# A change to a kernel

A Trainium2 kernel in raw Bass. Each change is traced through the code before it is run; then its result is given, and at the end why.

## The inputs

From the reference program:

~~~python
kernel_name = 'mk_cond_resid_d4_seqx_r4_c0a7e5'
~~~

The reference program's inputs, by name, type and shape:

~~~text
x: float32 [32, 64, 1024]
itok_B_0_23: int32 [32]
itok_B_0_7: int32 [32]
itok_B_0_31: int32 [32]
condB_scale: float32 [32]
itok_Bx4096x4096_0_255: int32 [32, 1024, 1024]
condB_wscale: float32 [32]
itok_Bx4096_0_255: int32 [32, 1024]
condB_bscale: float32 [32]
_lenS: int32 [32]
L0_cond_W: float32 [1024, 1024]
L0_cond_b: float32 [1024]
L0_cond_lora_As: float32 [32, 1024, 16]
L0_cond_lora_Bs: float32 [32, 16, 1024]
L1_cond_W: float32 [1024, 1024]
L1_cond_Wr: float32 [8, 1024]
L1_cond_A: float32 [8, 16, 1024]
L1_cond_B: float32 [8, 1024, 16]
L2_cond_weights: float32 [32, 64, 64]
L2_cond_biases: float32 [32, 1, 64]
L3_cond_weight: float32 [1024, 1024]
L3_cond_bias: float32 [1024]
~~~

## The kernel

This version passes the check below. Parts that the changes do not touch are left out, as marked.

~~~python
from contextlib import ExitStack
import concourse.bass as bass
from concourse import mybir
F32 = mybir.dt.float32
F32R = mybir.dt.float32r
I32 = mybir.dt.int32
U32 = mybir.dt.uint32
ALU = mybir.AluOpType
ACT = mybir.ActivationFunctionType
AX_X = mybir.AxisListType.X
ds = bass.ds
P = 128
BATCH, SEQ, D = 32, 64, 1024
T = BATCH * SEQ
KT = D // P
TT = T // P
GT = 256
NG = T // GT
GB = GT // SEQ
R = 16
NE = 8
ER = NE * R
AW = ER + NE
NB = 512
NQ = 32
HB = 4
HALF = HB * P
RING = 4
UP_Q = NQ * HB
# ... lines 30 to 35 left out
LANG_BIAS = 5.0
SCALING = 2.0
assert L0_Q + L1_UP * 2 * L1_QT == UP_Q and L0_Q + TT * (L1_QT + L3_QT) == 2 * UP_Q
def program(nc, x, scale, wscale, bscale, len_s, slot_id, lang_id, subj_id, wq, bq,
            W0, b0, lora_A, lora_B, W1, Wr, A1, B1, w2, bias2, W3, b3, y):
    w3_upper = nc.dram_tensor("w3_upper", (HALF, D), F32, kind="Internal").ap()
# ... lines 42 to 45 left out
    with ExitStack() as ctx:
        def sb(name, shape, dt=F32, where=ctx):
            return where.enter_context(nc.sbuf_tensor(name, shape, dt))
        def sem(name):
            return ctx.enter_context(nc.semaphore(name))
# ... lines 51 to 72 left out
        ps = ctx.enter_context(nc.psum_tensor("ps", [P, 8, NB], F32))
        def banks(b):
            return ps[:, b:b + 2, :].rearrange("p b n -> p (b n)")
        def tiles(b):
            return ps[:, b:b + 2, :].rearrange("p b (k n) -> p (b k) n", n=P)
# ... lines 78 to 87 left out
        def load_q(eng, block, expert, half):
            r0 = half * HALF + block * P
            eng.dma_start(ring[:, block, :], wq[ds(expert, 1), r0:r0 + P, :]
                          .rearrange("a p n -> p (a n)")).then_inc(ring_ld[block], 16)
        def stream_q(eng, it, per, n0, js, half):
            for j in js:
                eng.wait_ge(sum_done, it * per + (n0 + j + RING + 1))
                load_q(eng, j % RING, it * (per // RING) + (n0 - half * UP_Q + j + RING) // RING, half)
        def add_q(it, per, n0, js, half):
            for j in js:
                s = j % RING
                nc.vector.wait_ge(ring_ld[s], it * (4 * per) + 16 * ((n0 + j) // RING + 1))
                nc.vector.wait_ge(sum_done, it * per + (n0 + j + 1))
                expert = it * (per // RING) + (n0 - half * UP_Q + j) // RING
                nc.vector.scalar_tensor_tensor(
                    out=w3_sum[:, s, :], in0=ring[:, s, :], scalar=coef[:, ds(expert, 1)],
                    in1=w3_sum[:, s, :], op0=ALU.mult, op1=ALU.add).then_inc(sum_done, 1)
        class Prep:
            def __init__(self, name, rows, slots, strided=False):
                self.rows, self.slots, self.strided = rows, slots, strided
                self.ld = [sem(f"{name}_ld{d}") for d in range(slots)]
                self.ident = sem(f"{name}_ident")
                self.tp = sem(f"{name}_tp")
                self.hi = sem(f"{name}_hi")
                self.lo = sem(f"{name}_lo")
            def load(self, eng, i, src):
                part = slice(0, src.shape[0])
                eng.dma_start(self.rows[part, i % self.slots, :], src).then_inc(self.ld[i % self.slots], 16)
            def arrived(self, eng, i):
                eng.wait_ge(self.ld[i % self.slots], 16 * (i // self.slots + 1))
            def add_identity(self, eng, i, n):
                self.arrived(eng, i)
                diag = self.rows[:, i % self.slots, n * P:(n + 1) * P]
                nc.gpsimd.tensor_tensor(diag, diag, ident[:], ALU.add).then_inc(self.ident, 1)
            def transpose(self, i, pair):
                rows = self.rows[:, i % self.slots, :]
                for k in range(KT):
                    src = rows[:, k::KT] if self.strided else rows[:, k * P:(k + 1) * P]
                    last = nc.tensor.transpose(banks(2 * pair)[:, k * P:(k + 1) * P], src, ident[:])
                last.then_inc(self.tp, 1)
            def high(self, i, pair, c0, n=P):
                nc.scalar.wait_ge(self.tp, i + 1)
                nc.scalar.activation(w_hi[:, :, c0:c0 + n], tiles(2 * pair)[:, :, 0:n], ACT.Copy)\
                  .then_inc(self.hi, 1)
            def low(self, i, pair, c0, n=P):
                nc.vector.wait_ge(self.hi, i + 1)
                nc.vector.tensor_tensor(w_lo[:, :, c0:c0 + n], tiles(2 * pair)[:, :, 0:n],
                                        w_hi[:, :, c0:c0 + n].bitcast(F32), ALU.subtract).then_inc(self.lo, 1)
# ... lines 136 to 139 left out
        def split_x1_hi(it, d):
            if not (isinstance(it, int) and it == 0 and d == 0):
                nc.scalar.wait_ge(base_mm, it * 2 + d)
            nc.scalar.activation(x1_hi[:, d, :, :], act[:, :, ds(it * 2 * P + d * P, P)], ACT.Copy)\
              .then_inc(x1_hi_d, 1)
        def split_x1_lo(eng, it, d):
            eng.wait_ge(x1_hi_d, it * 2 + (d + 1))
            eng.tensor_tensor(x1_lo[:, d, :, :], act[:, :, ds(it * 2 * P + d * P, P)],
                              x1_hi[:, d, :, :].bitcast(F32), ALU.subtract).then_inc(x1_lo_d, 1)
        CUTS = (0, 388, 776, AW + D)
        PIECES = [(CUTS[i], CUTS[i + 1], max(CUTS[i], AW)) for i in range(3)]
        h1_mm = sem("h1_mm")
        h_own = sb("h_own", [P, GB, SEQ])
        hg = h_own[:].rearrange("p b s -> p (b s)")[:, 0:ER]
        logit = sb("logit", [P, NE], F32)
        top = sb("top", [P, NE], F32)
        top_i = sb("top_i", [P, NE], U32)
        top_f = sb("top_f", [P, 2], F32)
        gap = sb("gap", [P, 1], F32)
        e_gap = sb("e_gap", [P, 1], F32)
        e_sum = sb("e_sum", [P, 1], F32)
        g_w = sb("g_w", [P, 2], F32)
        g_one = sb("g_one", [P, 2, NE], F32)
        gate = sb("gate", [P, NE, 1], F32)
        gs = sem("gs")
        GS = 11
        gap_exp = sem("gap_exp")
        def exp_gap(it, d):
            nc.scalar.wait_ge(gs, it * (2 * GS) + (d * GS + 5))
            nc.scalar.activation(e_gap[:], gap[:], ACT.Exp).then_inc(gap_exp, 1)
        def gating(it, d, add):
            base = it * (2 * GS) + d * GS
            step = lambda n: nc.vector.wait_ge(gs, base + n)
            nc.vector.wait_ge(h1_mm, it * 2 + (d + 1))
            nc.vector.tensor_tensor(logit[:], ps[:, 3 * d, ER:AW],
                                    lang_bias[:, ds(it * 2 + d, 1), :].rearrange("p a e -> p (a e)"),
                                    ALU.add).then_inc(gs, 1)
            step(1)
            add(0)
            nc.vector.max(top[:], logit[:]).then_inc(gs, 1)
            step(2)
            add(1)
            nc.vector.max_index(top_i[:], top[:], logit[:]).then_inc(gs, 1)
            step(3)
            nc.vector.tensor_copy(top_f[:], top_i[:, 0:2]).then_inc(gs, 1)
            nc.vector.tensor_tensor(gap[:], top[:, 1:2], top[:, 0:1], ALU.subtract).then_inc(gs, 1)
            nc.vector.wait_ge(gap_exp, it * 2 + (d + 1))
            nc.vector.tensor_scalar(e_sum[:], e_gap[:], 1.0, None, ALU.add).then_inc(gs, 1)
            step(6)
            nc.vector.reciprocal(g_w[:, 0:1], e_sum[:]).then_inc(gs, 1)
            step(7)
            nc.vector.tensor_tensor(g_w[:, 1:2], g_w[:, 0:1], e_gap[:], ALU.mult).then_inc(gs, 1)
            step(8)
            for i in range(2):
                last = nc.vector.tensor_scalar(g_one[:, i, :], iota8[:], top_f[:, i:i + 1], g_w[:, i:i + 1],
                                               ALU.is_equal, ALU.mult)
            last.then_inc(gs, 1)
            step(9)
            nc.vector.tensor_tensor(gate[:, :, 0], g_one[:, 0, :], g_one[:, 1, :], ALU.add).then_inc(gs, 1)
            step(10)
            nc.vector.tensor_tensor(hg.rearrange("p (e r) -> p e r", e=NE),
                                    ps[:, 3 * d, 0:ER].rearrange("p (e r) -> p e r", e=NE),
                                    gate[:].to_broadcast([P, NE, R]), ALU.mult).then_inc(gs, 1)
        def l1_piece(d, i, ks=range(KT)):
            c0, c1, f = PIECES[i]
            xh, xl = x1_hi[:, d, :, :], x1_lo[:, d, :, :]
            for k in ks:
                for n, (a, b) in enumerate(((xh, w_hi), (xl, w_hi), (xh, w_lo))):
                    last = nc.tensor.matmul(ps[:, 3 * d + i, 0:c1 - c0], a[:, k, :], b[:, k, c0:c1],
                                            start=(k == 0 and n == 0),
                                            stop=(i == 0 and k == KT - 1 and n == 2))
            return last
        with ExitStack() as ph:
            A_raw = sb("A_raw", [P, GB, KT * R], F32, ph)
            xT_hi = x_hi[:].rearrange("p (k t) -> p k t", k=KT)
            xT_lo = x_lo[:].rearrange("p (k t) -> p k t", k=KT)
            A_hi = w_hi[:, :, 0:P]
            A_lo = w_lo[:, :, 0:P]
            B_st = sb("B_st", [P, D], F32R, ph)
            h_hi = sb("h_hi", [P, GT], F32R, ph)
            h_lo = sb("h_lo", [P, GT], F32R, ph)
            consts = h_own[:].rearrange("p b s -> p (b s)")
            scale_bc, wscale_bc, len_bc, len_f, lang_bc = (consts[:, n * NQ:(n + 1) * NQ] for n in range(5))
            len_bc, lang_bc = len_bc.bitcast(I32), lang_bc.bitcast(I32)
            lang_tt = sb("lang_tt", [P, TT, 1], F32, ph)
            same = sb("same", [P, 2 * GB], F32, ph)
            PAIRS = KT // 2
            HBANK = 6
            Y = [(4, 5, 7)[o % 3] for o in range(KT)]
            x_ld = [sem(f"x_ld{d}") for d in range(2)]
            A_ld, B_ld = sem("A_ld"), sem("B_ld")
            consts_ld, rows_ld = sem("consts_ld"), sem("rows_ld")
            len_d = sem("len_d")
            cst = sem("cst")
            dve_s = sem("dve_s")
            A_hi_d, A_lo_d, B_hi_d, B_lo_d = sem("A_hi_d"), sem("A_lo_d"), sem("B_hi_d"), sem("B_lo_d")
            xtp = sem("xtp")
            xhi_d, xlo_d = sem("xhi_d"), sem("xlo_d")
            x_used = sem("x_used")
            h_mm, h_own_d, h_hi_d, h_lo_d = sem("h_mm"), sem("h_own_d"), sem("h_hi_d"), sem("h_lo_d")
            w3_s0 = sem("w3_s0")
            y_mm = sem("y_mm")
            prep0 = Prep("w0", stage, RING, strided=True)
            PAIR0 = (2, 0, 1, 0, 1, 0, 1, 0)
            prep1 = Prep("w1", rows_in, 2)
            SEQ1 = ("A", 0, 1, 2, 3, 4, 5, 6, "R", 7, "B")
            PAIR1 = (0, 1, 0, 1, 0, 1, 0, 1, 3, 2, 3)
            ITEM_R, ITEM_B = SEQ1.index("R"), SEQ1.index("B")
            B1_raw = B_raw[:].rearrange("p (e j r) -> p e j r", e=NE, j=KT)
            b_by_j = rows_in[:, ITEM_B % 2, :].rearrange("p (j e r) -> p j e r", j=KT, e=NE)
            b1_ld, b_perm = sem("b1_ld"), sem("b_perm")
            LG = NG - 1
            ADDS1 = (3, 1, 2, 2, 2, 2, 2, 1, 1, 0)
            assert sum(ADDS1) == L0_QG + RING
            block = ph.enter_context(nc.Block())
            @block.sync
            def _(sp):
                def load_x(g):
                    for d in range(2):
                        sp.dma_start(rows_in[:, d, :], x_rows[ds(g * GT + d * P, P), :]).then_inc(x_ld[d], 16)
                def load_adapters(g):
                    for b in range(GB):
                        s = sp.value_load(slot_row[0:1, ds(g * GB + b, 1)], min_val=0, max_val=lora_A.shape[0] - 1)
                        sp.dma_start(A_raw[:, b, :], lora_A_v[ds(s, 1), :, :].rearrange("a p n -> p (a n)"))\
                          .then_inc(A_ld, 16)
                        for copy in range(2):
                            r0 = copy * GB * R + b * R
                            sp.dma_start(B_raw[r0:r0 + R, :], lora_B[ds(s, 1), :, :].rearrange("a r n -> (a r) n"))\
                              .then_inc(B_ld, 16)
                def load_w0(n):
                    if n >= RING:
                        sp.wait_ge(prep0.tp, n - RING + 1)
                    prep0.load(sp, n, W0[n * P:(n + 1) * P, :])
                load_x(0)
                for n in range(4):
                    load_w0(n)
                sp.wait_ge(rows_ld, 48)
                load_adapters(0)
                load_w0(4)
                load_w0(5)
                sp.dma_start(w3_sum[:], W3[0:HALF, :].rearrange("(b p) n -> p b n", p=P)).then_inc(w3_ld, 16)
                load_w0(6)
                load_w0(7)
                sp.wait_ge(xtp, PAIRS)
                load_x(1)
                sp.wait_ge(A_lo_d, 1)
                sp.wait_ge(B_lo_d, 1)
                load_adapters(1)
                for b in range(RING):
                    sp.wait_ge(prep0.tp, KT - RING + b + 1)
                    load_q(sp, b, 0, 0)
                stream_q(sp, 0, L0_QG, L0_N0, range(RING, 10), 0)
                sp.wait_ge(xtp, 2 * PAIRS)
                load_x(2)
                stream_q(sp, 0, L0_QG, L0_N0, range(10, L0_QG), 0)
                with sp.Fori(1, LG - 1) as g:
                    stream_q(sp, g, L0_QG, L0_N0, range(5), 0)
                    sp.wait_ge(A_lo_d, g + 1)
                    sp.wait_ge(B_lo_d, g + 1)
                    load_adapters(g + 1)
                    stream_q(sp, g, L0_QG, L0_N0, range(5, 10), 0)
                    sp.wait_ge(xtp, g * PAIRS + 2 * PAIRS)
                    load_x(g + 2)
                    stream_q(sp, g, L0_QG, L0_N0, range(10, L0_QG), 0)
                stream_q(sp, LG - 1, L0_QG, L0_N0, range(5), 0)
                sp.wait_ge(A_lo_d, LG)
                sp.wait_ge(B_lo_d, LG)
                load_adapters(LG)
                stream_q(sp, LG - 1, L0_QG, L0_N0, range(5, 10), 0)
                sp.wait_ge(xtp, NG * PAIRS)
                free_q = 0
                for i, what in enumerate(SEQ1):
                    if i >= 2:
                        sp.wait_ge(prep1.tp, i - 1)
                    if what == "A":
                        prep1.load(sp, i, A1.rearrange("e r n -> (e r) n"))
                    elif what == "R":
                        prep1.load(sp, i, Wr)
                    elif what != "B":
                        prep1.load(sp, i, W1[what * P:(what + 1) * P, :])
                    if i == 1:
                        stream_q(sp, LG - 1, L0_QG, L0_N0, range(10, L0_QG), 0)
                    if i >= 1:
                        more_q = min(ADDS1[i - 1], L0_QG + RING - free_q)
                        stream_q(sp, LG, L0_QG, L0_N0, range(free_q, free_q + more_q), 0)
                        free_q += more_q
                    if i == 1:
                        sp.wait_ge(B_lo_d, NG)
                        sp.dma_start(B1_raw.rearrange("p e j r -> p e (j r)"),
                                     B1.rearrange("e (p j) r -> p e (j r)", j=KT)).then_inc(b1_ld, 16)
            @block.gpsimd
            def _(pool):
                nc.gpsimd.memset(ident[:], 0.0).then_inc(cst, 1)
                pool.wait_ge(cst, 1)
                nc.gpsimd.affine_select(out=ident[:], in_=ident[:], compare_op=ALU.not_equal, fill=1.0, base=0,
                                        pattern=[[-1, P]], channel_multiplier=1).then_inc(cst, 1)
                for s, count in begin_with.items():
                    pool.sem_inc(s, count)
                nc.gpsimd.memset(same[:], SCALING).then_inc(cst, 1)
                pool.wait_ge(cst, 3)
                nc.gpsimd.affine_select(out=same[:], in_=same[:], compare_op=ALU.is_ge, fill=0.0, base=0,
                                        pattern=[[-R, 2 * GB]], channel_multiplier=1).then_inc(cst, 1)
                pool.wait_ge(cst, 4)
                nc.gpsimd.affine_select(out=same[:], in_=same[:], compare_op=ALU.is_ge, fill=0.0, base=R - 1,
                                        pattern=[[R, 2 * GB]], channel_multiplier=-1).then_inc(cst, 1)
                pool.wait_ge(cst, 5)
                nc.gpsimd.tensor_tensor(own[:, :, 0], same[:, 0:GB], same[:, GB:2 * GB], ALU.add).then_inc(cst, 1)
                nc.gpsimd.iota(iota8[:], pattern=[[1, NE]], base=0, channel_multiplier=0,
                               allow_small_or_imprecise_dtypes=True).then_inc(cst, 1)
                pool.wait_ge(rows_ld, 48)
                def split_A(g):
                    pool.wait_ge(A_hi_d, g + 1)
                    raw = A_raw[:].rearrange("p b (k r) -> p k b r", k=KT)
                    for copy in range(2):
                        cols = slice(copy * GB * R, (copy + 1) * GB * R)
                        hi = A_hi[:, :, cols].bitcast(F32).rearrange("p k (b r) -> p k b r", b=GB)
                        lo = A_lo[:, :, cols].rearrange("p k (b r) -> p k b r", b=GB)
                        last = nc.gpsimd.tensor_tensor(lo, raw, hi, ALU.subtract)
                    last.then_inc(A_lo_d, 1)
                def split_B(g):
                    pool.wait_ge(A_lo_d, g + 1)
                    pool.wait_ge(B_hi_d, g + 1)
                    low = slice(GB * R, P)
                    nc.gpsimd.tensor_tensor(B_st[low, :], B_raw[low, :], B_st[low, :].bitcast(F32),
                                            ALU.subtract).then_inc(B_lo_d, 1)
# ... lines 365 to 376 left out
                for i, what in enumerate(SEQ1):
                    if isinstance(what, int):
                        prep1.add_identity(pool, i, what)
            @block.scalar
            def _(act_e):
# ... lines 382 to 387 left out
                def split_A(g):
                    act_e.wait_ge(A_ld, g * (16 * GB) + 16 * GB)
                    raw = A_raw[:].rearrange("p b (k r) -> p k b r", k=KT)
                    for copy in range(2):
                        cols = slice(copy * GB * R, (copy + 1) * GB * R)
                        last = nc.scalar.activation(A_hi[:, :, cols].rearrange("p k (b r) -> p k b r", b=GB),
                                                    raw, ACT.Copy)
                    last.then_inc(A_hi_d, 1)
                def split_B(g):
                    act_e.wait_ge(B_ld, g * (32 * GB) + 32 * GB)
                    nc.scalar.activation(B_st[:], B_raw[:], ACT.Copy).then_inc(B_hi_d, 1)
                def split_x(g):
                    for j in range(PAIRS):
                        act_e.wait_ge(xtp, g * PAIRS + (j + 1))
                        if not (isinstance(g, int) and g == 0):
                            act_e.wait_ge(x_used, (g - 1) * PAIRS + (j + 1))
                        nc.scalar.activation(xT_hi[:, 2 * j:2 * j + 2, :].rearrange("p k t -> p (k t)"),
                                             ps[:, j, :], ACT.Copy).then_inc(xhi_d, 1)
                def out(g, o):
                    act_e.wait_ge(y_mm, g * KT + (o + 1))
                    nc.scalar.activation(act[:, o, ds(g * GT, GT)], ps[:, Y[o], 0:GT], ACT.Identity,
                                         bias=b0_col[:, o:o + 1]).then_inc(y_out, 1)
                def split_h(g):
                    act_e.wait_ge(h_own_d, g + 1)
                    nc.scalar.activation(h_hi[:], h_own[:].rearrange("p b s -> p (b s)"), ACT.Copy)\
                      .then_inc(h_hi_d, 1)
                def end_of_group(g):
                    out(g, 5)
                    split_A(g + 1)
                    out(g, 6)
                    split_x(g + 1)
                    out(g, KT - 1)
                    split_B(g + 1)
                def w0_high(n):
                    prep0.high(n, PAIR0[n], AW + n * P)
# ... lines 423 to 439 left out
                end_of_group(0)
                with act_e.Fori(1, LG) as g:
                    split_h(g)
                    for o in range(5):
                        out(g, o)
                    end_of_group(g)
                def w1_high(i):
                    if i == ITEM_R:
                        prep1.high(i, PAIR1[i], ER, NE)
                        act_e.wait_ge(b1_ld, 16)
                        nc.scalar.activation(b_by_j, B1_raw.rearrange("p e j r -> p j e r"), ACT.Copy)\
                          .then_inc(b_perm, 1)
                    elif i == ITEM_B:
                        act_e.wait_ge(prep1.tp, i + 1)
                        nc.scalar.activation(b1_hi[:].rearrange("q (p j) -> q j p", j=KT), tiles(2 * PAIR1[i]),
                                             ACT.Copy, scale=SCALING).then_inc(prep1.hi, 1)
                    else:
                        prep1.high(i, PAIR1[i], 0 if i == 0 else AW + SEQ1[i] * P)
                split_h(LG)
                w1_high(0)
                w1_high(1)
                out(LG, 0)
                out(LG, 1)
                for o in range(2, KT):
                    w1_high(o)
                    out(LG, o)
                act_e.wait_ge(y_out, 2 + KT)
                split_x1_hi(0, 0)
# ... lines 468 to 472 left out
            def _(pe):
                pe.wait_ge(cst, 2)
                def transpose_x(g):
                    for d in range(2):
                        pe.wait_ge(x_ld[d], g * 16 + 16)
                    for j in range(PAIRS):
                        for k in (2 * j, 2 * j + 1):
                            for d in range(2):
                                c = (k % 2) * GT + d * P
                                last = nc.tensor.transpose(ps[:, j, c:c + P], rows_in[:, d, k::KT], ident[:])
                        last.then_inc(xtp, 1)
                def adapters(g):
                    pe.wait_ge(A_lo_d, g + 1)
                    for k in range(KT):
                        if k % 2 == 0:
                            pe.wait_ge(xlo_d, g * PAIRS + (k // 2 + 1))
                        for n, (a, b) in enumerate(((A_hi, xT_hi), (A_lo, xT_hi), (A_hi, xT_lo))):
                            last = nc.tensor.matmul(ps[:, HBANK, 0:GT], a[:, k, :], b[:, k, :],
                                                    start=(k == 0 and n == 0), stop=(k == KT - 1 and n == 2))
                    last.then_inc(h_mm, 1)
                def base(g, o):
                    pe.wait_ge(y_out, g * KT + (o + 1 if o < 2 else o))
                    cols = slice(AW + o * P, AW + (o + 1) * P)
                    for k in range(KT):
                        for n, (a, b) in enumerate(((w_hi, xT_hi), (w_lo, xT_hi), (w_hi, xT_lo))):
                            last = nc.tensor.matmul(ps[:, Y[o], 0:GT], a[:, k, cols], b[:, k, :],
                                                    start=(k == 0 and n == 0), stop=False)
                        if o == KT - 1 and k % 2:
                            last.then_inc(x_used, 1)
                def lora(o):
                    cols = slice(o * P, (o + 1) * P)
                    nc.tensor.matmul(ps[:, Y[o], 0:GT], B_st[:, cols], h_hi[:], start=False, stop=False)
                    nc.tensor.matmul(ps[:, Y[o], 0:GT], B_st[:, cols], h_lo[:], start=False, stop=True)\
                      .then_inc(y_mm, 1)
                def wait_h(g):
                    pe.wait_ge(h_lo_d, g + 1)
                    pe.wait_ge(B_lo_d, g + 1)
                def w0_transpose(n):
                    pe.wait_ge(prep0.ident, n + 1)
                    if n in (1, 2):
                        pe.wait_ge(xlo_d, 2 * n)
                    elif n > 2:
                        pe.wait_ge(prep0.lo, n - 1)
                    prep0.transpose(n, PAIR0[n])
# ... lines 517 to 529 left out
                for o in range(2, KT):
# ... lines 531 to 535 left out
                    if o == 5:
                        pe.wait_ge(prep0.lo, KT)
                        transpose_x(1)
                with pe.Fori(1, LG) as g:
                    adapters(g)
                    base(g, 0)
# ... lines 542 to 550 left out
                def w1_transpose(i):
# ... lines 552 to 555 left out
                    elif pair >= 2:
                        pe.wait_ge(y_out, LG * KT + 2 + (6 if pair == 3 else KT))
                    if what == "R":
                        prep1.arrived(pe, i)
# ... lines 560 to 566 left out
                    elif what == "B":
                        pe.wait_ge(b_perm, 1)
                    else:
                        pe.wait_ge(prep1.ident, what + 1)
                    prep1.transpose(i, pair)
                adapters(LG)
                base(LG, 0)
                w1_transpose(0)
                base(LG, 1)
                w1_transpose(1)
                wait_h(LG)
                lora(0)
                lora(1)
                for o in range(2, KT):
                    w1_transpose(o)
                    base(LG, o)
                    lora(o)
                w1_transpose(ITEM_R)
                w1_transpose(ITEM_R + 1)
                pe.wait_ge(x1_lo_d, 1)
                pe.wait_ge(prep1.lo, ITEM_R + 1)
                l1_piece(0, 0).then_inc(h1_mm, 1)
                w1_transpose(ITEM_B)
                l1_piece(0, 1)
            @block.vector
            def _(dve):
                def split_x(g):
                    for j in range(PAIRS):
                        dve.wait_ge(xhi_d, g * PAIRS + (j + 1))
                        pair = slice(2 * j, 2 * j + 2)
                        nc.vector.tensor_tensor(xT_lo[:, pair, :].rearrange("p k t -> p (k t)"), ps[:, j, :],
                                                xT_hi[:, pair, :].bitcast(F32).rearrange("p k t -> p (k t)"),
                                                ALU.subtract).then_inc(xlo_d, 1)
                def own_h(g):
                    dve.wait_ge(h_mm, g + 1)
                    nc.vector.tensor_tensor(h_own[:], ps[:, HBANK, 0:GT].rearrange("p (b s) -> p b s", b=GB),
                                            own[:].to_broadcast([P, GB, SEQ]), ALU.mult).then_inc(h_own_d, 1)
                def low_h(g):
                    dve.wait_ge(h_hi_d, g + 1)
                    nc.vector.tensor_tensor(h_lo[:], h_own[:].rearrange("p b s -> p (b s)"), h_hi[:].bitcast(F32),
                                            ALU.subtract).then_inc(h_lo_d, 1)
                def add(g, a, b):
                    add_q(g, L0_QG, L0_N0, range(a, b), 0)
                def w0_low(n):
                    prep0.low(n, PAIR0[n], AW + n * P)
                split_x(0)
                for n in range(3):
                    w0_low(n)
                dve.wait_ge(consts_ld, 64)
                nc.vector.tensor_tensor(coef[:], scale_bc, wscale_bc, ALU.mult).then_inc(dve_s, 1)
                half = P // 2
                nc.vector.tensor_copy(lang_tt[0:half, :, 0], lang_bc[0:half, 0::2]).then_inc(dve_s, 1)
                nc.vector.tensor_copy(lang_tt[half:P, :, 0], lang_bc[half:P, 1::2]).then_inc(dve_s, 1)
                dve.wait_ge(len_d, 1)
                nc.vector.tensor_tensor(len_f, len_f, scale_bc, ALU.mult).then_inc(dve_s, 1)
                dve.wait_ge(dve_s, 4)
                nc.vector.reduce_sum(s0[:], len_f, AX_X).then_inc(dve_s, 1)
                w0_low(3)
                dve.wait_ge(cst, 7)
                dve.wait_ge(dve_s, 5)
                own_h(0)
                nc.vector.tensor_tensor(lang_bias[:], lang_tt[:].to_broadcast([P, TT, NE]),
                                        iota8[:].rearrange("p (a e) -> p a e", a=1).to_broadcast([P, TT, NE]),
                                        ALU.is_equal).then_inc(dve_s, 1)
                low_h(0)
                dve.wait_ge(dve_s, 6)
                nc.vector.tensor_scalar(lang_bias[:], lang_bias[:], LANG_BIAS, None, ALU.mult).then_inc(dve_s, 1)
                w0_low(4)
                w0_low(5)
                dve.wait_ge(w3_ld, 16)
                for b in range(HB):
                    nc.vector.tensor_scalar(w3_sum[:, b, :], w3_sum[:, b, :], s0[:, 0:1], None, ALU.add)\
                      .then_inc(w3_s0, 1)
                w0_low(6)
                dve.wait_ge(w3_s0, HB)
                add(0, RING, RING + 1)
                w0_low(7)
                add(0, RING + 1, 10)
                split_x(1)
                add(0, 10, L0_QG)
                with dve.Fori(1, LG) as g:
                    add(g, 0, 2)
                    own_h(g)
                    add(g, 2, 3)
                    low_h(g)
                    add(g, 3, 10)
                    split_x(g + 1)
                    add(g, 10, L0_QG)
                def w1_low(i):
                    if i == ITEM_R:
                        prep1.low(i, PAIR1[i], ER, NE)
                    elif i == ITEM_B:
                        dve.wait_ge(prep1.hi, i + 1)
                        perm = "q (p j) -> q j p"
                        nc.vector.scalar_tensor_tensor(
                            out=b1_lo[:].rearrange(perm, j=KT), in0=tiles(2 * PAIR1[i]), scalar=SCALING,
                            in1=b1_hi[:].bitcast(F32).rearrange(perm, j=KT),
                            op0=ALU.mult, op1=ALU.subtract).then_inc(prep1.lo, 1)
                    else:
                        prep1.low(i, PAIR1[i], 0 if i == 0 else AW + SEQ1[i] * P)
                add(LG, 0, 2)
                own_h(LG)
                add(LG, 2, ADDS1[0])
                low_h(LG)
                added = ADDS1[0]
                for i in range(KT):
                    w1_low(i)
                    add(LG, added, added + ADDS1[i + 1])
                    added += ADDS1[i + 1]
                split_x1_lo(dve, 0, 0)
                for i in (ITEM_R, ITEM_R + 1):
                    w1_low(i)
                gating(0, 0, lambda j: None)
                w1_low(ITEM_B)
        with ExitStack() as l1:
            w2_bd = sb("w2_bd", [P, 2, P], F32, l1)
            bias_bc = sb("bias_bc", [P, 2, 1, P], F32, l1)
            hg_hi = sb("hg_hi", [P, P], F32R, l1)
            hg_lo = sb("hg_lo", [P, P], F32R, l1)
            OUT2 = 6
            hgt, y1_mm, l2_mm = (sem(n) for n in ("hgt", "y1_mm", "l2_mm"))
            hg_hi_d, hg_lo_d = sem("hg_hi_d"), sem("hg_lo_d")
            prep3 = Prep("w3", stage, RING)
            w2_zero, w2_ld = sem("w2_zero"), [sem(f"w2_ld{d}") for d in range(2)]
            w2_d = sem("w2_d")
            block = l1.enter_context(nc.Block())
            @block.sync
            def _(sp):
                per, n0 = 2 * L1_QT, L0_Q
                last = TT // 2 - 1
                with sp.Fori(0, L1_UP - 1) as it:
                    stream_q(sp, it, per, n0, range(per), 0)
                stream_q(sp, L1_UP - 1, per, n0, range(per - RING), 0)
                for b in range(HB):
                    sp.wait_ge(sum_done, UP_Q + b + 1)
                    sp.dma_start(w3_upper[b * P:(b + 1) * P, :], w3_sum[:, b, :]).then_inc(up_st[b], 16)
                    stream_q(sp, L1_UP - 1, per, n0, [per - RING + b], 1)
                with sp.Fori(L1_UP, last) as it:
                    stream_q(sp, it, per, n0, range(per), 1)
                stream_q(sp, last, per, n0, range(per - RING), 1)
                for b in range(HB):
                    sp.wait_ge(up_st[b], 16)
                    sp.wait_ge(sum_done, L0_Q + TT * L1_QT + b + 1)
                    prep3.load(sp, b, w3_upper[b * P:(b + 1) * P, :])
            @block.gpsimd
            def _(pool):
                def load(it, d):
                    for c in range(2):
                        s = pool.value_load(subj_row[0:1, ds(it * 4 + (2 * d + c), 1)], min_val=0,
                                            max_val=w2.shape[0] - 1)
                        part = slice(c * SEQ, (c + 1) * SEQ)
                        pool.dma_start(w2_bd[part, d, part], w2[ds(s, 1), :, :].rearrange("a c n -> (a c) n"))\
                            .then_inc(w2_ld[d], 16)
                        pool.dma_start(bias_bc[:, d, 0, part],
                                       bias2[ds(s, 1), :, :].rearrange("a b n -> (a b) n").to_broadcast([P, SEQ]))\
                            .then_inc(w2_ld[d], 16)
                def tile(it, d):
                    pool.wait_ge(w2_ld[d], it * 64 + 64)
                    nc.gpsimd.tensor_tensor(w2_bd[:, d, :], w2_bd[:, d, :], ident[:], ALU.add).then_inc(w2_d, 1)
                def reload(it, d):
                    pool.wait_ge(x3_out, it * 2 + d)
                    load(it, d)
                nc.gpsimd.memset(w2_bd[:], 0.0).then_inc(w2_zero, 1)
                pool.wait_ge(w2_zero, 1)
                load(0, 0)
                load(0, 1)
                split_x1_lo(pool, 0, 1)
                tile(0, 0)
                tile(0, 1)
                split_x1_lo(pool, 1, 0)
                last = TT // 2 - 1
                with pool.Fori(1, last) as it:
                    reload(it, 0)
                    split_x1_lo(pool, it, 1)
                    tile(it, 0)
                    reload(it, 1)
                    split_x1_lo(pool, it + 1, 0)
                    tile(it, 1)
                reload(last, 0)
                split_x1_lo(pool, last, 1)
                tile(last, 0)
                reload(last, 1)
                tile(last, 1)
            @block.scalar
            def _(act_e):
                def tile(it, d, nxt):
                    n1 = d + 1
                    if nxt:
                        split_x1_hi(*nxt)
                    if not (isinstance(it, int) and it == 0 and d == 0):
                        exp_gap(it, d)
                    act_e.wait_ge(hgt, it * 2 + n1)
                    nc.scalar.activation(hg_hi[:], ps[:, OUT2, 0:P], ACT.Copy).then_inc(hg_hi_d, 1)
                    act_e.wait_ge(y1_mm, it * 2 + n1)
                    for i, (c0, c1, f) in enumerate(PIECES):
                        piece = nc.scalar.activation(x2[:, f - AW:c1 - AW], ps[:, 3 * d + i, f - c0:c1 - c0], ACT.Copy)
                    piece.then_inc(x2_d, 1)
                tile(0, 0, (0, 1))
                tile(0, 1, (1, 0))
                with act_e.Fori(1, TT // 2 - 1) as it:
                    tile(it, 0, (it, 1))
                    tile(it, 1, (it + 1, 0))
                tile(TT // 2 - 1, 0, (TT // 2 - 1, 1))
                tile(TT // 2 - 1, 1, None)
            @block.tensor
            def _(pe):
                def l2(it, d):
                    n1 = d + 1
                    pe.wait_ge(x2_d, it * 2 + (n1 + 2))
                    pe.wait_ge(w2_d, it * 2 + n1)
                    pe.wait_ge(x3_out, it * 2 + n1)
                    for k in range(KT):
                        cols = slice(k * P, (k + 1) * P)
                        last = nc.tensor.matmul(banks(OUT2)[:, cols], x2[:, cols], w2_bd[:, d, :],
                                                start=True, stop=True)
                    last.then_inc(l2_mm, 1)
                def tile(it, d, prev):
                    n1 = d + 1
                    first_tile = isinstance(it, int) and it == 0 and d == 0
                    if not first_tile:
                        pe.wait_ge(x1_lo_d, it * 2 + n1)
                        pe.wait_ge(x2_d, it * 2 + n1)
                        l1_piece(d, 0).then_inc(h1_mm, 1)
                        l1_piece(d, 1)
                    if prev:
                        l2(*prev)
                    l1_piece(d, 2, range(6))
                    pe.wait_ge(gs, it * (2 * GS) + (d + 1) * GS)
                    pe.wait_ge(x3_out, it * 2 + n1)
                    nc.tensor.transpose(ps[:, OUT2, 0:P], hg, ident[:]).then_inc(hgt, 1)
                    last = l1_piece(d, 2, range(6, KT))
                    last.then_inc(base_mm, 1)
                    pe.wait_ge(hg_lo_d, it * 2 + n1)
                    for i, (c0, c1, f) in enumerate(PIECES):
                        for n, (a, b) in enumerate(((hg_hi, b1_hi), (hg_lo, b1_hi), (hg_hi, b1_lo))):
                            last = nc.tensor.matmul(ps[:, 3 * d + i, f - c0:c1 - c0], a[:], b[:, f - AW:c1 - AW],
                                                    start=False, stop=(n == 2), skip_group_check=(i == 0))
                    last.then_inc(y1_mm, 1)
                tile(0, 0, None)
                tile(0, 1, (0, 0))
                with pe.Fori(1, TT // 2) as it:
                    tile(it, 0, (it - 1, 1))
                    tile(it, 1, (it, 0))
                l2(TT // 2 - 1, 1)
            @block.vector
            def _(dve):
                def out_x3(it, d):
                    dve.wait_ge(l2_mm, it * 2 + (d + 1))
                    nc.vector.tensor_tensor(act[:, :, ds(it * 2 * P + d * P, P)], tiles(OUT2),
                                            bias_bc[:, d, :, :].to_broadcast([P, KT, P]), ALU.add).then_inc(x3_out, 1)
                def tile(it, d, prev, half):
                    def add(a, b):
                        if isinstance(it, int) and it == L1_UP:
                            begin = [j for j in range(d * L1_QT + a, d * L1_QT + b) if j < HB]
                            for j in begin:
                                dve.wait_ge(ring_ld[j], 16 * (UP_Q // RING + 1))
                                dve.wait_ge(up_st[j], 16)
                                nc.vector.tensor_scalar(w3_sum[:, j, :], ring[:, j, :], coef[:, 0:1], None, ALU.mult)\
                                  .then_inc(sum_done, 1)
                            a += len(begin)
                        add_q(it, 2 * L1_QT, L0_Q, range(d * L1_QT + a, d * L1_QT + b), half)
                    if isinstance(it, int) and it == 0 and d == 0:
                        add(0, 5)
                    else:
                        add(0, 3)
                        gating(it, d, lambda j: add(3 + j, 4 + j))
                    if prev:
                        out_x3(*prev)
                    add(5, 6)
                    dve.wait_ge(hg_hi_d, it * 2 + (d + 1))
                    nc.vector.tensor_tensor(hg_lo[:], ps[:, OUT2, 0:P], hg_hi[:].bitcast(F32), ALU.subtract)\
                      .then_inc(hg_lo_d, 1)
                    add(6, 8)
                def pair(it, half):
                    tile(it, 0, (it - 1, 1), half)
                    tile(it, 1, (it, 0), half)
                tile(0, 0, None, 0)
                tile(0, 1, (0, 0), 0)
                with dve.Fori(1, L1_UP) as it:
                    pair(it, 0)
                pair(L1_UP, 1)
                with dve.Fori(L1_UP + 1, TT // 2) as it:
                    pair(it, 1)
                out_x3(TT // 2 - 1, 1)
        with ExitStack() as l3:
            b3_bc = B_raw
            x3_hi, x3_lo = x1_hi, x1_lo
            y_sb = sb("y_sb", [P, 2, NB], F32, l3)
            low_rows = rows_in
            bq_i = low_rows[0:NQ, 0, :].bitcast(I32)
            bq_f = y_sb[0:NQ, :, :].rearrange("p a n -> p (a n)")
            sc_col = sb("sc_col", [NQ, 2], F32, l3)
            cb = sb("cb", [NQ, 1], F32, l3)
            cb_bc = sb("cb_bc", [NQ, P], F32, l3)
            ones = sb("ones", [NQ, P], F32, l3)
            b3_ld, b3_s, b3_mm, bq_cv, b3_out = (sem(n) for n in ("b3_ld", "b3_s", "b3_mm", "bq_cv", "b3_out"))
            x3_hi_d, x3_lo_d, y3_mm = sem("x3_hi_d"), sem("x3_lo_d"), sem("y3_mm")
            y3_st = [sem(f"y3_st{d}") for d in range(2)]
            low_ld, low_w = sem("low_ld"), sem("low_w")
            low_id, low_tp, low_hi, low_lo = (sem(n) for n in ("low_id", "low_tp", "low_hi", "low_lo"))
            PER, N0 = 2 * L3_QT, L0_Q + TT * L1_QT
            ITS = TT // 2
            LOW_BANKS = (2, 4, 6, 2)
            block = l3.enter_context(nc.Block())
            @block.sync
            def _(sp):
                def store(it, d, half):
                    sp.wait_ge(y3_out, it * 2 + (half * TT + d + 3))
                    sp.dma_start(y_rows[ds(it * 2 * P + d * P, P), half * NB:(half + 1) * NB], y_sb[:, d, :])\
                      .then_inc(y3_st[d], 16)
                sp.dma_start(sc_col[:, 0:1], scale.rearrange("(n a) -> n a", a=1)).then_inc(b3_ld, 16)
                sp.dma_start(sc_col[:, 1:2], bscale.rearrange("(n a) -> n a", a=1)).then_inc(b3_ld, 16)
                sp.dma_start(bq_i, bq).then_inc(b3_ld, 16)
                sp.dma_start(b3_bc[:], row(b3).to_broadcast([P, D])).then_inc(b3_ld, 16)
                for b in range(HB):
                    sp.wait_ge(prep3.tp, b + 1)
                    load_q(sp, b, (N0 - UP_Q) // RING, 1)
                sp.wait_ge(bq_cv, 1)
                for pair in range(2):
                    if pair:
                        sp.wait_ge(low_w, 2)
                    r0 = HALF + pair * 2 * P
                    sp.dma_start(low_rows[:], W3[r0:r0 + 2 * P, :].rearrange("(b p) n -> p b n", p=P))\
                      .then_inc(low_ld, 16)
                with sp.Fori(0, ITS - 1) as it:
                    for d in range(2):
                        stream_q(sp, it, PER, N0, range(d * L3_QT, (d + 1) * L3_QT), 1)
                        store(it, d, 0)
                for d in range(2):
                    store(ITS - 1, d, 0)
                with sp.Fori(0, ITS) as it:
                    for d in range(2):
                        store(it, d, 1)
                for d in range(2):
                    sp.wait_ge(y3_st[d], 2 * 16 * ITS)
            @block.gpsimd
            def _(pool):
                for b in range(HB):
                    prep3.add_identity(pool, b, b)
                for b in range(HB):
                    pool.wait_ge(sum_done, 2 * UP_Q + RING - HB + b + 1)
                    diag = w3_sum[:, b, (HB + b) * P:(HB + b + 1) * P]
                    nc.gpsimd.tensor_tensor(diag, diag, ident[:], ALU.add).then_inc(low_id, 1)
            @block.scalar
            def _(act_e):
                def split(it, d, half):
                    if not (isinstance(it, int) and it == 0 and half == 0):
                        act_e.wait_ge(y3_mm, it * 2 + (half * TT + d - 1))
                    nc.scalar.activation(x3_hi[:, d, :, :], act[:, :, ds(it * 2 * P + d * P, P)], ACT.Copy)\
                      .then_inc(x3_hi_d, 1)
                for b in range(HB):
                    prep3.high(b, b, AW + b * P)
                split(0, 0, 0)
                act_e.wait_ge(b3_ld, 64)
                nc.scalar.activation(bq_f, bq_i, ACT.Copy).then_inc(bq_cv, 1)
                split(0, 1, 0)
                with act_e.Fori(1, ITS) as it:
                    for d in range(2):
                        split(it, d, 0)
                for d in range(2):
                    split(0, d, 1)
                for b in range(HB):
                    act_e.wait_ge(low_tp, b + 1)
                    o = AW + (HB + b) * P
                    nc.scalar.activation(w_hi[:, :, o:o + P], tiles(LOW_BANKS[b]), ACT.Copy)\
                      .then_inc(low_hi, 1)
                with act_e.Fori(1, ITS) as it:
                    for d in range(2):
                        split(it, d, 1)
            @block.tensor
            def _(pe):
                def half_of_l3(half):
                    with pe.Fori(0, ITS) as it:
                        for d in range(2):
                            pe.wait_ge(x3_lo_d, it * 2 + (half * TT + d + 1))
                            pe.wait_ge(y3_out, it * 2 + (half * TT + d + 1))
                            xh, xl = x3_hi[:, d, :, :], x3_lo[:, d, :, :]
                            cols = slice(AW + half * NB, AW + (half + 1) * NB)
                            for k in range(KT):
                                for n, (a, b) in enumerate(((xh, w_hi), (xl, w_hi), (xh, w_lo))):
                                    last = nc.tensor.matmul(ps[:, d, :], a[:, k, :], b[:, k, cols],
                                                            start=(k == 0 and n == 0), stop=(k == KT - 1 and n == 2))
                            last.then_inc(y3_mm, 1)
                for b in range(HB):
# ... lines 951 to 971 left out
            def _(dve):
                def split(it, d, half):
                    dve.wait_ge(x3_hi_d, it * 2 + (half * TT + d + 1))
                    nc.vector.tensor_tensor(x3_lo[:, d, :, :], act[:, :, ds(it * 2 * P + d * P, P)],
                                            x3_hi[:, d, :, :].bitcast(F32), ALU.subtract).then_inc(x3_lo_d, 1)
                def out(it, d, half):
                    dve.wait_ge(y3_mm, it * 2 + (half * TT + d + 1))
                    if not (isinstance(it, int) and it == 0 and half == 0):
                        dve.wait_ge(y3_st[d], it * 16 + 16 * half * ITS)
                    nc.vector.tensor_tensor(y_sb[:, d, :], ps[:, d, :], b3_bc[:, half * NB:(half + 1) * NB],
                                            ALU.add).then_inc(y3_out, 1)
                def tile(it, d, nxt, low=()):
                    split(*nxt)
                    if low:
                        dve.wait_ge(low_ld, 16 * (low[0] // 2 + 1))
                        for b in low:
                            dve.wait_ge(sum_done, N0 + RING + it * PER + d * L3_QT)
                            nc.vector.scalar_tensor_tensor(
                                out=w3_sum[:, b, :], in0=low_rows[:, b % 2, :], scalar=s0[:, 0:1],
                                in1=w3_sum[:, b, :], op0=ALU.add, op1=ALU.add).then_inc(low_w, 1)
                        dve.wait_ge(low_w, low[-1] + 1)
                    add_q(it, PER, N0, range(d * L3_QT, (d + 1) * L3_QT), 1)
                    out(it, d, 0)
# ... lines 995 to 1006 left out
                LAST = ITS - 1
# ... lines 1008 to 1029 left out
_INS = ["x", "condB_scale", "condB_wscale", "condB_bscale", "_lenS", "itok_B_0_23", "itok_B_0_7",
# ... lines 1031 to 1033 left out
def kernel(**inputs):
# ... lines 1035 to 1039 left out
    for name in _INS:
        a = np.ascontiguousarray(inputs[name])
        arrays[f"in_{name}"] = a
        args.append(nc.dram_tensor(f"in_{name}", a.shape, mybir.dt.from_np(a.dtype), kind="ExternalInput").ap())
    args.append(nc.dram_tensor("out", (BATCH, SEQ, D), F32, kind="ExternalOutput").ap())
# ... lines 1045 to 1047 left out
~~~

## The check

Each version is built for the chip and then run in the instruction-level simulator with its race detector on. The run must end, and the outputs must be finite and agree with the reference within bounds. A version can fail by a data race, a semaphore race, a deadlock, NaN or inf, wrong values, a read of memory that it has not written, or a refusal by the build. The simulator fills memory that was never written with NaN and refuses most reads of bytes that still belong to an earlier tile.

## Change 1, to the kernel above

~~~diff
--- before.py
+++ after.py
@@ -249,7 +249,7 @@
             b_by_j = rows_in[:, ITEM_B % 2, :].rearrange("p (j e r) -> p j e r", j=KT, e=NE)
             b1_ld, b_perm = sem("b1_ld"), sem("b_perm")
             LG = NG - 1
-            ADDS1 = (3, 1, 2, 2, 2, 2, 2, 1, 1, 0)
+            ADDS1 = (1, 1, 1, 2, 2, 2, 2, 2, 3, 0)
             assert sum(ADDS1) == L0_QG + RING
             block = ph.enter_context(nc.Block())
             @block.sync
@@ -664,9 +664,8 @@
                             op0=ALU.mult, op1=ALU.subtract).then_inc(prep1.lo, 1)
                     else:
                         prep1.low(i, PAIR1[i], 0 if i == 0 else AW + SEQ1[i] * P)
-                add(LG, 0, 2)
+                add(LG, 0, ADDS1[0])
                 own_h(LG)
-                add(LG, 2, ADDS1[0])
                 low_h(LG)
                 added = ADDS1[0]
                 for i in range(KT):
@@ -729,8 +728,8 @@
                 nc.gpsimd.memset(w2_bd[:], 0.0).then_inc(w2_zero, 1)
                 pool.wait_ge(w2_zero, 1)
                 load(0, 0)
+                split_x1_lo(pool, 0, 1)
                 load(0, 1)
-                split_x1_lo(pool, 0, 1)
                 tile(0, 0)
                 tile(0, 1)
                 split_x1_lo(pool, 1, 0)
@@ -825,18 +824,20 @@
                                   .then_inc(sum_done, 1)
                             a += len(begin)
                         add_q(it, 2 * L1_QT, L0_Q, range(d * L1_QT + a, d * L1_QT + b), half)
-                    if isinstance(it, int) and it == 0 and d == 0:
-                        add(0, 5)
+                    first = isinstance(it, int) and it == 0 and d == 0
+                    if first:
+                        add(0, 2)
                     else:
                         add(0, 3)
                         gating(it, d, lambda j: add(3 + j, 4 + j))
                     if prev:
                         out_x3(*prev)
-                    add(5, 6)
+                    if not first:
+                        add(5, 6)
                     dve.wait_ge(hg_hi_d, it * 2 + (d + 1))
                     nc.vector.tensor_tensor(hg_lo[:], ps[:, OUT2, 0:P], hg_hi[:].bitcast(F32), ALU.subtract)\
                       .then_inc(hg_lo_d, 1)
-                    add(6, 8)
+                    add(2 if first else 6, 8)
                 def pair(it, half):
                     tile(it, 0, (it - 1, 1), half)
                     tile(it, 1, (it, 0), half)
~~~

### Trace

**Step 1. The hunks.**
- `ADDS1` is redistributed. It drives `stream_q` on sync and `add_q` on vector in the last L0 group, and touches `sum_done`, `ring_ld`, `ring` and `w3_sum`.
- Vector prologue of group LG: `add(LG, 0, ADDS1[0])` now precedes `own_h`, and the add between `own_h` and `low_h` is gone.
- L1 gpsimd: `split_x1_lo(pool, 0, 1)` moves ahead of `load(0, 1)`. It touches `x1_hi_d`, `x1_lo_d`, `w2_bd`, `bias_bc` and `w2_ld[1]`.
- L1 vector, tile (0,0): adds 0..4, 5, 6..7 become 0..1, then `hg_lo`, then 2..7. It touches `hg_hi_d`, `hg_lo_d` and PSUM bank 6.

**Step 2. Constants.** Old sum: 3+1+2+2+2+2+2+1+1+0 = 16. New sum: 1+1+1+2+2+2+2+2+3+0 = 16. The assert holds, so `L0_QG` = 12.

Group 0 adds begin at j = 4 with a ring count of 16, so `L0_N0` = -4. An add waits for `n0 + j + 1` and must find the add of j-4 complete. A stream waits for `n0 + j + 5` and must find add j complete. Both fit if `sum_done` starts at 4. That value comes from `begin_with`, whose contents are left out, but the change does not touch it.

**Step 3. Does the new pacing deadlock sync against vector?** The running totals of `ADDS1` are 1, 2, 3, 5, 7, 9, 11, 13, 16, 16. Sync step i loads item i, then streams up to the total of index i-1. Vector, after `w1_low(i)`, adds up to the total of index i+1. Add j in LG needs the load from stream j-4.

First trips:
- Step 0 loads item 0. Step 1 loads item 1 with no `prep1.tp` wait, streams j = 10, 11 of LG-1 (filling slots for LG adds 2 and 3), then streams LG j = 0, which waits for add 0.
- Vector performs add 0 first; its data is from LG-1 stream 8, issued earlier. No later work blocks it.
- Step 2 waits `prep1.tp` ≥ 1, loads item 2, and streams j = 1 after add 1. Add 1 follows `w1_low(0)`, which needs only item 0.
- Step 3 loads item 3 and streams j = 2, after add 2, which follows `w1_low(1)`.

Middle:
- `w1_low(2)` is followed by adds 3, 4. Add 4 needs stream 0, from step 1.
- Step 4 loads item 4, then streams 3, 4.
- `w1_low(3)` precedes adds 5, 6, which need streams 1, 2 from steps 2 and 3.
- `w1_low(4)` precedes adds 7, 8, which need streams 3, 4. Step 5 loads item 5 and streams 5, 6 after `w1_low(3)`'s adds.
- `w1_low(5)` precedes adds 9, 10, which need streams 5, 6.
- `w1_low(6)` precedes adds 11, 12, which need streams 7, 8 from step 6.

Last:
- `w1_low(7)` precedes adds 13, 14, 15, which need streams 9, 10, 11. Step 7 issues 9 and 10; step 8 issues 11 and 12.
- Step 8 waits `prep1.tp` ≥ 7 and, for stream 11, add 11. Both come before add 15.
- Step 9 waits `prep1.tp` ≥ 8, loads W1 block 7, then streams 13..15 after adds 13..15. `w1_low(7)` needs only item 7, loaded at step 7.
- Step 10 streams nothing, as `min(0, ...)` is 0.

Every required load is issued in an earlier position of the chain. The middle lines of `w1_transpose` are left out and unchanged; vector's `w1_low` order and the item order are unchanged too.

**Step 4. Is any ring block overwritten early, or skipped?** `stream_q` waits for the add of its own j before `load_q` reuses the slot. Each ring semaphore has one load in flight, since the next load follows the add that waited for the previous one. That meets the Trainium skill's warning on DMA engines about two transfers in flight that share one semaphore, where the later one can fill the count waited for. Streams still end at j = 15. With it = 7, stream 12 loads expert 21+3 = 24; the first L1 add has n0 = 96, expert 24. The handoff is intact.

**Step 5. Does bringing `own_h` and `low_h` together expose a read of `h_own`?** The vector page of the Trainium skill warns that its pipeline drain does not make a same-engine read after write safe. `low_h` begins with `dve.wait_ge(h_hi_d, g + 1)`. ACT raises that only after `act_e.wait_ge(h_own_d, g + 1)`, which `own_h` increments on completion. The write is ordered through two semaphores; the removed add carried no wait that anyone else needed. The old contents of `h_lo` were read by `lora` of LG-1, before `adapters(LG)` in TensorE order, and `own_h` waits `h_mm`. PE's `wait_h(LG)` is reached without depending on any add now.

**Step 6. Is the B1 load early?** With fewer streams in step 1, sync reaches it sooner. `sp.wait_ge(B_lo_d, NG)` still stands in front of it. `split_B` on gpsimd increments that after `B_hi_d`, so both readers of `B_raw` have finished. PE reads `B_st`, other memory.

**Step 7. The gpsimd move.** `split_x1_lo` waits `x1_hi_d` ≥ 2. The first count is from L0, the second from ACT's `split_x1_hi(0, 1)`, the first thing in `tile(0, 0, (0, 1))`. That waits `base_mm` ≥ 1. Either `begin_with` covers this, or PE's tile (0,0) supplies it; does that tile need gpsimd? With `prev` None it runs no `l2`, needs `gs` ≥ 11 from the earlier `gating(0, 0)`, and `x3_out` ≥ 1, which vector cannot have produced yet and so must be pre-counted. No `w2_d` wait lies before `base_mm`. There is no cycle in either case.

`load(0, 1)` still follows `w2_zero`, and `tile(0, 1)` waits `w2_ld[1]` ≥ 64. The split touches `x1_lo` slot 1 and `act`, disjoint from `w2_bd` and `bias_bc`; its operands are all SBUF, legal for gpsimd. The `x1_lo_d` count of 1 came from the previous block, so 2 is unambiguous.

**Step 8. The first L1 vector tile.** Adds 0..1, then 2..7: eight, none twice, none lost. `add` special-cases `it == L1_UP`; L0 makes 96 adds, and 96 + 16·L1_UP = 128 gives 2, so it = 0 is ordinary. For a loop value `first` is False, and the other tiles trace as before.

Can waiting on `hg_hi_d` after two adds stall? ACT needs `hgt`, PE needs `gs` and `x3_out`, none needing adds 2..7. Sync blocks on stream 2 meanwhile, but supplies nothing else in this block. `hg_lo` reads bank 6 after ACT's read completed, so the PSUM page's bank collision is avoided; PE writes bank 2 in `l1_piece(0, 2)` and does not return to bank 6 before waiting `hg_lo_d` and, in `l2`, later counts. Tile (0,1)'s gating rewrites `hg` after vector has passed `hg_hi_d` ≥ 1, hence after the transpose.

**Step 9. Weighing.** No fault found. The riskiest access is add 15 of group LG reading ring slot 3, filled by stream 11; `nc.vector.wait_ge(ring_ld[s], ...)` closes it, and step 8 of sync issues that load before anything that depends on add 15. The remaining doubt is in left-out lines. The forecast is a pass.

Verdict before the run: it passes the check (chance of passing: 92 in 100).

### Result

The version passed the check.

## Why change 1 passed

A near version deadlocked:

~~~text
DeadlockException: Deadlock detected!
simulate(): machine quiescent with 5 timeline(s) still parked — deadlock:
  Core 0: SP waits for DVE, DVE waits for PL, PL waits for SP.
  The program has branches, so an instruction said to be still to come may never run.
  Core 0: SP is stuck at I-591 (DMACopy, kernel.py:90): sum_done (Sem104) is 97 and must be >= 98. DVE I-3384 (TensorScalarPtr, kernel.py:102) would add 1, but comes 3 instructions after I-2314, where DVE is stuck; 79 more instructions would add to it.
[cut]
~~~

From that version to this one:

~~~diff
--- before.py
+++ after.py
@@ -250,5 +250,5 @@
             b1_ld, b_perm = sem("b1_ld"), sem("b_perm")
             LG = NG - 1
-            ADDS1 = (1, 0, 1, 1, 2, 2, 2, 2, 2, 3)
+            ADDS1 = (1, 1, 1, 2, 2, 2, 2, 2, 3, 0)
             assert sum(ADDS1) == L0_QG + RING
             block = ph.enter_context(nc.Block())
~~~

The most fragile place is that vector and sync read `ADDS1` differently. Vector adds `ADDS1[0]`, then `ADDS1[i + 1]` for `i in range(KT)`: indices 0 to 8. Sync uses `ADDS1[i - 1]` up to i = 10: indices 0 to 9. `assert sum(ADDS1) == L0_QG + RING` covers all ten, so it does not prove that vector issues 16 adds.

The rule comes from the code: index 9 must be 0. In `(1, 1, 1, 2, 2, 2, 2, 2, 3, 0)` it is; vector's nine entries sum to 16, and adds 13 to 15 follow `w1_low(7)`.

The near tuple ends in 3. Vector stops at 13 adds, giving `sum_done` 4 + 8 + 72 + 13 = 97, the message's value (4 is the preset inferred from the waits). At i = 10 sync issues stream 13, which waits 84 + (-4 + 13 + 4 + 1) = 98: "is 97 and must be >= 98". The next DVE add is beyond where DVE is stuck. That DVE, PL and SP meet at the end of this block is likely; the message does not name it.

Both assignments pass the assert. The simulator pass settles nothing about a chip.

The trace in hindsight. The forecast was right. Step 3 decided it: vector reaches "up to the total of index i+1", adds 13 to 15 follow `w1_low(7)`, and sync's step 10 streams nothing. It did not say that a nonzero index 9 would strand sync, the near version's fault.

Step 5 is false in "reached without depending on any add now": `adapters(LG)` waits `xlo_d` from `split_x(g + 1)`, queued after `add(g, 3, 10)` at g = LG - 1. Nor can `wait_h(LG)` pass before add 0, since `low_h(LG)` follows it. Both are harmless.

Step 8 is false in "supplies nothing else in this block": sync also stores `w3_upper`, which raises the `up_st` counts that vector waits for at it = `L1_UP`, and loads for `prep3`. Both come long after tile (0, 0), so the verdict stands.

Steps 2 and 7 leaned on unprinted `begin_with`; step 3 on partly printed `w1_transpose`. The pass, with the message's 97, supports the preset of 4 and shows no stall.

To carry over. When a pacing table is redistributed, list which indices each engine's loop consumes; an assert on the whole sum does not show that the producer issues every step the consumer waits for.
